# A change to a kernel

A Trainium2 kernel in Tile for eight cores. Each change is traced through the code before it is run; then its result is given, and at the end why.

## The inputs

From the reference program:

~~~python
kernel_name = 'mk_prb_d1_jaxref_r4_4adf6a'
~~~

The reference program's inputs, by name, type and shape, before any split over the cores:

~~~text
L0_attn_x: bfloat16 [1, 2048, 512]
L0_attn_x_q: bfloat16 [1, 1, 512]
L0_attn_x_k: bfloat16 [1, 1, 512]
L0_attn_x_v: bfloat16 [1, 1, 512]
L0_attn_Wq: bfloat16 [512, 512]
L0_attn_Wk: bfloat16 [512, 512]
L0_attn_Wv: bfloat16 [512, 512]
L0_attn_emb0: bfloat16 [1, 1, 512]
L0_attn_emb1: bfloat16 [1, 1, 512]
L0_ffn_Wr: bfloat16 [64, 512]
L0_ffn_router_bias: bfloat16 [64]
L0_ffn_affinity: bfloat16 [64, 4]
L0_ffn_te_W1: bfloat16 [256, 512]
L0_ffn_te_b1: bfloat16 [256]
L0_ffn_te_W2: bfloat16 [4, 256]
L0_ffn_te_b2: bfloat16 [4]
L0_ffn_Wg: bfloat16 [64, 512, 128]
L0_ffn_Wu: bfloat16 [64, 512, 128]
L0_ffn_Wd: bfloat16 [64, 128, 512]
L0_ffn_Sg: bfloat16 [2, 512, 512]
L0_ffn_Su: bfloat16 [2, 512, 512]
L0_ffn_Sd: bfloat16 [2, 512, 512]
~~~

## The kernel

This version passes the check below. Parts that the changes do not touch are left out, as marked.

~~~python
import numpy as np
import ml_dtypes
import concourse.bass as bass
from concourse import mybir
from concourse.kernels.custom_comms.mesh import (
    tile_mesh_allgather_device,
    tile_mesh_alltoall_device,
)
BF = mybir.dt.bfloat16
F32 = mybir.dt.float32
I32 = mybir.dt.int32
U32 = mybir.dt.uint32
ALU = mybir.AluOpType
ACTF = mybir.ActivationFunctionType
AX = mybir.AxisListType
ALL = [list(range(8))]
NT = 20
NTS = 16
CAP = 152
RH = 8 * CAP
NX = NT - 8
T = 2048
TH = 0.001
def input_shard_spec():
    return {"L0_attn_x": (None, ("core_a", "core_b", "hbm"), None)}
def kernel(tc, ins, outs):
# ... lines 27 to 32 left out
    rows = lambda a: np.tile(np.asarray(a, dtype=np.float64)[None, :], (128, 1))
# ... lines 34 to 46 left out
    def build(parts, dt):
        off, o = {}, 0
        for n, a in parts:
            off[n] = (o, a.shape[1])
            o += a.shape[1]
        return off, np.concatenate([a for _, a in parts], 1).astype(dt)
# ... lines 53 to 58 left out
    xn_own_d = nc.dram_tensor("xn_own_d", [256, 512], BF)
    ret_d = nc.dram_tensor("ret_d", [2 * RH, 512], BF)
    xn_all_d = ret_d[0:T, :]
    rcv_d = [nc.dram_tensor(f"rcv{i}_d", [RH + 16, 512], BF) for i in range(2)]
    from contextlib import ExitStack
    with ExitStack() as st:
        cst = st.enter_context(tc.tile_pool(name="cst", bufs=1))
        wk = st.enter_context(tc.tile_pool(name="wk", bufs=2))
        ps = st.enter_context(tc.tile_pool(name="ps", bufs=1, space=bass.MemoryType.PSUM))
        def ps1(tag, shape, dt=F32):
            return ps.tile(list(shape), dt, tag=tag, bufs=2 if tag in "Sgy" else 1, name="ps" + tag)
        def psS(shape=(128, 512), dt=F32):
            return ps1("S", shape, dt)
        turn = [0]
        def psR(shape=(128, 512), dt=F32):
            turn[0] += 1
            return ps1("Sg"[turn[0] % 2], shape, dt)
        ET = mybir.EngineType
        with tc.manual_schedule():
            def after(dma, ev):
                tc.add_manual_dep(getattr(dma, "ins", dma), getattr(ev, "ins", ev).name, mybir.DependencyInfo(mybir.DependencyClass.Sync, mybir.DependencyReason.DATA), reason="keep the DMA rings short")
            cbt = cst.tile(list(cb.shape), BF, name="cbt")
            cft = cst.tile(list(cf.shape), F32, name="cft")
            B = lambda n: cbt[:, offb[n][0]:offb[n][0] + offb[n][1]]
            C = lambda n: cft[:, offf[n][0]:offf[n][0] + offf[n][1]]
            xo = cst.tile([128, 2, 512], BF, name="xo")
            Wr_n = cst.tile([64, 512], BF, name="Wr_n")
            te1_n = cst.tile([128, 2, 512], BF, name="te1_n")
            te2_n = cst.tile([4, 256], BF, name="te2_n")
            aff = cst.tile([128, 64, 4], BF, name="aff")
            b1 = cst.tile([128, 2], BF, name="b1")
            b2 = cst.tile([128, 4], BF, name="b2")
            rb = cst.tile([128, 64], BF, name="rb")
            bef = cst.tile([1, 1024], BF, name="bef")
            ownm = cst.tile([128, 16], F32, name="ownm")
            mix = cst.tile([128, 3, 4], BF, name="mix")
            wn = {c: cst.tile([128, 4, 512], BF, name="wn" + c) for c in "qkv"}
            def load_wn(c):
                return nc.sync.dma_start(out=wn[c][:], in_=ins["L0_attn_W" + c][:, :].rearrange("(o p) d -> p o d", p=128))
# ... lines 98 to 109 left out
            kbt = cst.tile([65, T], BF, name="kbt")
            qb = cst.tile([65, T], BF, name="qb")
            va = cst.tile([128, 16, 65], BF, name="va")
            zero = cst.tile([128, 512], BF, name="zero")
# ... lines 114 to 118 left out
            warm = cst.tile([1, 2], F32, name="warm")
            nc.gpsimd.memset(warm[:], 0.0)
            nc.scalar.activation(warm[:, 0:1], warm[:, 0:1], ACTF.Gelu)
            bs = cst.tile([128, 2, 6], F32, name="bs")
            mv = cst.tile([128, 2, 2], F32, name="mv")
# ... lines 124 to 127 left out
            rs = cst.tile([128, 2], F32, name="rs")
            ve = cst.tile([128, 2], F32, name="ve")
            nc.vector.tensor_scalar(ve[:], mv[:, :, 1], 1e-5, None, op0=ALU.add)
            mh = cst.tile([128, 2], F32, name="mh")
            nc.gpsimd.memset(mh[:], -0.5)
            nc.gpsimd.tensor_tensor(rs[:], ve[:], mh[:], op=ALU.pow)
            xn = cst.tile([128, 2, 512], BF, name="xn")
            for i in range(2):
                nc.vector.tensor_scalar(xn[:, i, :], xo[:, i, :], mv[:, i, 0:1], rs[:, i:i + 1], op0=ALU.subtract, op1=ALU.mult)
            xT = cst.tile([128, 4, 256], BF, name="xT")
            pt = ps1("t", [128, 4, 256], BF)
            for k in range(4):
                for i in range(2):
                    nc.tensor.transpose(pt[:, k, i * 128:(i + 1) * 128], xo[:, i, k * 128:(k + 1) * 128], identb)
            nc.scalar.copy(xT[:], pt[:])
            pw = ps1("o", [128, 4, 64], BF)
            for k in range(4):
                nc.tensor.transpose(pw[:, k, :], Wr_n[:, k * 128:(k + 1) * 128], identb[0:64, 0:64])
            WrT = cst.tile([128, 4, 64], BF, name="WrT")
            nc.vector.tensor_copy(WrT[:], pw[:])
            te1T = cst.tile([128, 4, 256], BF, name="te1T")
            pt3 = psS((128, 4, 256), BF)
            for k in range(4):
                for o in range(2):
                    nc.tensor.transpose(pt3[:, k, o * 128:(o + 1) * 128], te1_n[:, o, k * 128:(k + 1) * 128], identb)
            nc.scalar.copy(te1T[:], pt3[:])
            pt4 = ps1("y", [128, 2, 4], BF)
            for o in range(2):
                nc.tensor.transpose(pt4[:, o, :], te2_n[:, o * 128:(o + 1) * 128], identb[0:4, 0:4])
            te2T = cst.tile([128, 2, 4], F32, name="te2T")
            nc.vector.tensor_copy(te2T[:], pt4[:])
            pm = ps1("y", [128, 8])
            for k in range(4):
                for i in range(2):
# ... lines 162 to 164 left out
            xms = cst.tile([128, 8], F32, name="xms")
            ev_xms = nc.vector.tensor_copy(xms[:], pm[:])
            xma = cst.tile([128, 8, 8], F32, name="xma")
# ... lines 168 to 173 left out
            emb = cst.tile([128, 2, 512], BF, name="emb")
            embh = cst.tile([128, 2, 64], BF, name="embh")
# ... lines 176 to 178 left out
            WgS = cst.tile([128, 2, 8, 4, 128], BF, name="WgS")
            WdS = cst.tile([128, 8, 512], BF, name="WdS")
            Sgu = cst.tile([128, 2, 2, 4, 512], BF, name="Sgu", tag="big0")
            Sg, Su = Sgu[:, 0], Sgu[:, 1]
            Sd = cst.tile([128, 2, 4, 512], BF, name="Sd")
            def load_w(w, h):
                nmn = ("Wg", "Wu")[w]
                return nc.sync.dma_start(out=WgS[:, w, h * 4:h * 4 + 4].rearrange("p e k f -> p e (k f)"), in_=ins["L0_ffn_" + nmn][bass.ds(pid * 8 + h * 4, 4), :, :].rearrange("e (p k) f -> p e (k f)", k=4))
            def load_d(h):
                return nc.sync.dma_start(out=WdS[:, h * 4:h * 4 + 4], in_=ins["L0_ffn_Wd"][bass.ds(pid * 8 + h * 4, 4), :, :].rearrange("e f d -> f e d"))
            def load_s(tl, nmn, i):
                return nc.sync.dma_start(out=tl[:, i], in_=ins["L0_ffn_" + nmn][i].rearrange("(k p) d -> p k d", p=128))
            tile_mesh_allgather_device(tc, xn_all_d, xn_own_d[:, :], replica_groups=ALL)
            load_s(Sg, "Sg", 0)
            xnT = cst.tile([128, 4, 257], BF, name="xnT")
# ... lines 194 to 198 left out
            mixf = cst.tile([128, 3, 4], F32, name="mixf")
            nc.vector.tensor_copy(mixf[:], mix[:])
            D = cst.tile([128, 4, 256], BF, name="D")
            inT = cst.tile([128, 3, 4, 256], BF, name="inT")
            def mixin(ci):
                for k in range(4):
                    nc.scalar.activation(inT[:, ci, k, :], D[:, k, :], ACTF.Copy, scale=mixf[:, ci, k:k + 1])
            def mixadd(ci):
                nc.vector.tensor_add(inT[:, ci, :, :], inT[:, ci, :, :], xnT[:, :, 1:257])
            wT = {c: cst.tile([128, 4, 512], BF, name=f"wT{c}") for c in "qkv"}
            def wtrans(c, hs=(0, 1), eng=None):
                for h in hs:
                    ptw = psR((128, 2, 512), BF)
                    for k in range(2):
                        for o in range(4):
                            nc.tensor.transpose(ptw[:, k, o * 128:(o + 1) * 128], wn[c][:, o, (2 * h + k) * 128:(2 * h + k + 1) * 128], identb)
                    (eng or nc.scalar.copy)(wT[c][:, 2 * h:2 * h + 2, :], ptw[:])
            pr = ps1("o", [128, 3, 64])
            for k in range(4):
                nc.tensor.matmul(pr[:, 2, :], B("ones"), WrT[:, k, :], start=(k == 0), stop=(k == 3))
# ... lines 219 to 221 left out
            cs = cst.tile([128, 64], F32, name="cs")
            nc.vector.tensor_copy(cs[:], pr[:, 2, :])
            Lraw = cst.tile([128, 2, 64], F32, name="Lraw")
            nm = cst.tile([128, 2], F32, name="nm")
            nc.vector.tensor_scalar(nm[:], mv[:, :, 0], -1.0, None, op0=ALU.mult)
            for i in range(2):
                tmp = wk.tile([128, 64], F32, name="tmpl")
                nc.vector.scalar_tensor_tensor(tmp[:], cs[:], nm[:, i:i + 1], pr[:, i, :], op0=ALU.mult, op1=ALU.add)
                nc.vector.tensor_scalar(Lraw[:, i, :], tmp[:], rs[:, i:i + 1], None, op0=ALU.mult)
            LBr = cst.tile([128, 2, 64], F32, name="LBr")
            bc2 = lambda ap: ap.unsqueeze(1).to_broadcast([128, 2, 64])
            nc.vector.tensor_tensor(LBr[:], Lraw[:], bc2(rb[:]), op=ALU.add)
            wtrans("q", (0,))
            xmT = cst.tile([128, 4], F32, name="xmT")
            nc.vector.tensor_reduce(out=xmT[:], in_=xma[:, :, 0:4].rearrange("p r k -> p k r"), axis=AX.X, op=ALU.add)
            xmh = cst.tile([128, 2, 4], BF, name="xmh")
            nc.vector.tensor_copy(xmh[:, 0, :], xmT[:])
            nc.vector.tensor_sub(xmh[:, 1, :], xmT[:], xmh[:, 0, :])
            prv = cst.tile([128, 4, 8], F32, name="prv")
# ... lines 241 to 243 left out
            nc.vector.tensor_sub(D[:], xnT[:, :, 0:256], xnT[:, :, 1:257])
            ph = ps1("t", [128, 2])
            for o in range(2):
                for k in range(4):
                    for w in range(2):
                        nc.tensor.matmul(ph[:, o:o + 1], te1T[:, k, o * 128:(o + 1) * 128], xmh[:, w, k:k + 1], start=(k == 0 and w == 0), stop=(k == 3 and w == 1))
            h1 = cst.tile([128, 2, 128], F32, name="h1")
            for o in range(2):
                nc.scalar.activation(h1[:, o, :], ph[:, o:o + 1].to_broadcast([128, 128]), ACTF.Gelu, bias=b1[:, o:o + 1], scale=1.0 / T)
            wtrans("q", (1,))
            pz = ps1("t", [128, 4])
            for o in range(2):
                nc.tensor.matmul(pz[:], h1[:, o, :], te2T[:, o, :], start=(o == 0), stop=(o == 1))
            nc.scalar.activation(warm[:, 1:2], warm[:, 1:2], ACTF.Exp)
            z = cst.tile([128, 4], F32, name="z")
            ev_z = nc.vector.tensor_add(z[:], pz[:], b2[:])
            zm = cst.tile([128, 4], F32, name="zm")
# ... lines 261 to 269 left out
            dom = cst.tile([128, 64], F32, name="dom")
            daf = cst.tile([128, 64, 4], F32, name="daf")
            nc.vector.tensor_tensor(daf[:], aff[:], z[:].unsqueeze(1).to_broadcast([128, 64, 4]), op=ALU.mult)
            nc.vector.tensor_reduce(out=dom[:], in_=daf[:], axis=AX.X, op=ALU.add)
            qks = cst.tile([128, 8, 256], BF, name="qks")
            qks4 = qks[:].rearrange("p (m two) t -> p two m t", two=2)
            def qk(ci, c, hs=None):
                for h in (range(2) if hs is None else hs):
                    pq = psR((128, 2, 256))
                    for m in range(2):
                        for k in range(4):
                            nc.tensor.matmul(pq[:, m, :], wT[c][:, k, (2 * h + m) * 128:(2 * h + m + 1) * 128], inT[:, ci, k, :], start=(k == 0), stop=(k == 3))
                    for two in range(2):
                        nc.scalar.copy(qks4[ci * 64:(ci + 1) * 64, two, 2 * h:2 * h + 2], pq[two * 64:(two + 1) * 64])
            LB = cst.tile([128, 2, 64], F32, name="LB")
            nc.vector.tensor_tensor(LB[:], LBr[:], bc2(dom[:]), op=ALU.add)
            v8 = cst.tile([128, 2, 8], F32, name="v8")
            rep = cst.tile([128, 2, 64], F32, name="rep")
# ... lines 288 to 292 left out
            M = cst.tile([128, 2, 64], BF, name="M")
            nc.vector.tensor_tensor(M[:], LB[:], rep[:], op=ALU.is_gt)
            pk = ps1("y", [128, 6, 64])
            for i in range(2):
                nc.tensor.matmul(pk[:, 0, :], B("ones"), M[:, i, :], start=(i == 0), stop=(i == 1))
            cown = cst.tile([1, 64], BF, name="cown")
            nc.scalar.copy(cown[:], pk[0:1, 0, :])
            mixadd(0)
            embm = cst.tile([128, 512], F32, name="embm")
            base = cst.tile([128, 2, 512], F32, name="base")
            cnt = cst.tile([1, 8, 64], BF, name="cnt")
# ... lines 304 to 308 left out
            nc.tensor.matmul(pk[:, 1, :], B("ustr"), M[:, 0, :], start=True, stop=True)
            nc.tensor.matmul(pk[:, 2, :], B("ones"), M[:, 0, :], start=True, stop=False)
            nc.tensor.matmul(pk[:, 2, :], B("ustr"), M[:, 1, :], start=False, stop=True)
            nc.tensor.matmul(pk[:, 3, :], B("ustr"), M[:, 1, :], start=True, stop=True)
            for i in range(2):
                nc.tensor.matmul(pk[:, 4 + i, :], B("ones"), M[:, i, :], start=True, stop=True)
            pb = ps1("t", [128, 2, 64])
            inc = cst.tile([128, 2, 64], BF, name="inc")
            Mf = M[:].rearrange("p i e -> p (i e)")
            incf = inc[:].rearrange("p i e -> p (i e)")
            nc.vector.tensor_tensor_scan(incf, B("rm64"), Mf, 0.0, op0=ALU.mult, op1=ALU.add)
            rk = cst.tile([128, 5, 64], F32, name="rk")
# ... lines 321 to 333 left out
            A = cst.tile([128, 8, 256], BF, name="A", tag="te1T")
            tile_mesh_alltoall_device(tc, A[:], qks[:], "R p S t -> S p R t", replica_groups=ALL)
            loc = cst.tile([128, 2, 64], F32, name="loc")
            nc.vector.tensor_tensor_scan(loc[:].rearrange("p i e -> p (i e)"), B("rm8"), rk[:, 3:5, :].rearrange("p i e -> p (i e)"), 0.0, op0=ALU.mult, op1=ALU.add)
            nc.vector.tensor_sub(loc[:], loc[:], rk[:, 3:5, :])
            Qp = cst.tile([128, 2, 64], F32, name="Qp")
            nc.vector.tensor_tensor(Qp[:], rk[:, 0:3:2, :], loc[:], op=ALU.add)
            nc.vector.tensor_scalar(Qp[:], Qp[:], 255.0, None, op0=ALU.min)
            def pick(dst, src):
                for i in range(2):
                    for j in range(4):
                        junk = wk.tile([128, 64], F32, name="junk", bufs=4)
                        nc.vector.scalar_tensor_tensor(junk[:], inc[:, i, :], float(j + 1), src[:, i, :], op0=ALU.is_equal, op1=ALU.mult, accum_out=dst[:, i * 4 + j:i * 4 + j + 1])
            w8 = lambda n, dt=F32: cst.tile([128, 8], dt, name=n)
            nti = cst.tile([128, 2, 64], I32, name="nti")
# ... lines 349 to 351 left out
            ntx = cst.tile([128, 64], F32, name="ntx")
            nc.vector.tensor_scalar(ntx[:], nti[:, 1, :], -1.0, 0.0, op0=ALU.add, op1=ALU.max)
            gr = cst.tile([128, 2, 64], F32, name="gr")
            nc.vector.tensor_tensor(gr[:], rk[:, 0:2, :], bc2(pb[:, 0, :]), op=ALU.add)
            Xi = cst.tile([128, 64], F32, name="Xi")
            nc.vector.tensor_tensor_scan(Xi[:], B("rm8")[:, 0:64], ntx[:], 0.0, op0=ALU.mult, op1=ALU.add)
            dd = cst.tile([128, 64], F32, name="dd")
# ... lines 359 to 361 left out
            tt = cst.tile([128, 2, 64], F32, name="tt")
# ... lines 363 to 369 left out
            pji = cst.tile([128, 4, 8], I32, name="pji")
# ... lines 371 to 374 left out
            hl = cst.tile([128, 3, 8], F32, name="hl")
# ... lines 376 to 379 left out
            hb = cst.tile([128, 2, 8], BF, name="hb")
            nc.vector.tensor_copy(hb[:], hl[:, 1:3, :])
            shg = cst.tile([128, 8, 256], BF, name="shg", tag="wTk")
            shu = cst.tile([128, 8, 2, 256], BF, name="shu")
            def shared_in(m):
                pg = psR((128, 2, 256))
                for w, tl in ((0, Sg), (1, Su)):
                    for k in range(4):
                        nc.tensor.matmul(pg[:, w, :], tl[:, m // 4, k, (m % 4) * 128:(m % 4 + 1) * 128], xnT[:, k, 1:257], start=(k == 0), stop=(k == 3))
                nc.scalar.activation(shg[:, m, :], pg[:, 0, :], ACTF.Tanh, scale=0.5)
                nc.scalar.copy(shu[:, m], pg[:])
            after(load_d(0), ev_hl)
            oh0 = cst.tile([128, 8, 128], BF, name="oh0", tag="xn")
            oh = cst.tile([128, 2, 8, 128], BF, name="oh")
            hoh = cst.tile([128, 8, 8 * NT], BF, name="hoh", tag="bef")
            ptb = ps1("o", [128, 2, 8 * NT])
            b8 = lambda ap, n: ap.unsqueeze(2).to_broadcast([128, 8, n])
            nc.vector.tensor_tensor(oh0[:], B("iota128").unsqueeze(1).to_broadcast([128, 8, 128]), b8(hb[:, 0, :], 128), op=ALU.is_equal)
            for c in range(5):
# ... lines 399 to 412 left out
            tb = cst.tile([128, 8, 2, NT], BF, name="tb")
            ev_tb = nc.vector.tensor_copy(tb[:].rearrange("p s w n -> p w s n"), ptb[:].rearrange("p w (s n) -> p w s n", s=8))
            rt = cst.tile([128, 8, 2, NT], BF, name="rt")
            tile_mesh_alltoall_device(tc, rt[:].rearrange("p r v n -> p r (v n)"), tb[:].rearrange("p s v n -> p s (v n)"), "R p S f -> S p R f", replica_groups=ALL)
            Af = A[:].rearrange("p r t -> p (r t)")
            hold = cst.tile([128, T], BF, name="hold", tag="wnq")
            up = cst.tile([128, T], BF, name="up", tag="wnk")
# ... lines 420 to 422 left out
            wn_ = lambda n, dt=F32: cst.tile([128, NT], dt, name=n)
            nz = cst.tile([128, 8, NT], F32, name="nz")
            ev_nz = nc.vector.scalar_tensor_tensor(nz[:], rt[:, :, 0, :], 0.0, C("src256").unsqueeze(2).to_broadcast([128, 8, NT]), op0=ALU.not_equal, op1=ALU.mult)
            so, s1, s2, ab = wn_("so"), wn_("s1"), wn_("s2"), wn_("ab")
            nc.vector.tensor_reduce(out=so[:], in_=nz[:].rearrange("p r n -> p n r"), axis=AX.X, op=ALU.add)
            nc.vector.tensor_reduce(out=s1[:], in_=rt[:, :, 0, :].rearrange("p r n -> p n r"), axis=AX.X, op=ALU.add)
            nc.vector.tensor_scalar(ab[:], s1[:], -1.0, 0.0, op0=ALU.add, op1=ALU.max)
            gidx, sidx = wn_("gidx", I32), wn_("sidx", I32)
            ev_g = nc.vector.tensor_tensor(gidx[:], ab[:], so[:], op=ALU.add)
            after(load_w(0, 1), ev_tb)
            load_w(1, 1)
            vs = cst.tile([128, 2, 512], BF, name="vs", tag="xT")
            for i in range(2):
                pv_ = psR()
                for k in range(4):
                    nc.tensor.matmul(pv_[:], inT[:, 2, k, i * 128:(i + 1) * 128], wT["v"][:, k, :], start=(k == 0), stop=(k == 3))
                nc.scalar.activation(vs[:, i, :], pv_[:], ACTF.Tanh, scale=0.5)
            xgs = []
            for s in range(NTS):
                xg = cst.tile([128, 512], BF, name=f"xg{s}")
                ev = nc.gpsimd.indirect_dma_start(out=xg[:], out_offset=None, in_=ret_d[:, :], in_offset=bass.IndirectOffsetOnAxis(ap=gidx[:, s:s + 1], axis=0))
                xgs.append(xg)
                if s == 2:
                    tile_mesh_alltoall_device(tc, va[:].rearrange("p (r i) f -> p r i f", i=2)[:, :, :, 0:64], vs[:], "R p i (S f) -> S p R i f", replica_groups=ALL)
                late = {2: lambda: load_s(Sg, "Sg", 1), 4: lambda: load_s(Su, "Su", 1), 6: lambda: load_d(1), 12: lambda: load_s(Sd, "Sd", 0), 14: lambda: load_s(Sd, "Sd", 1)}
                if s in late:
                    after(late[s](), ev)
            bits = cst.tile([128, T], BF, name="bits", tag="oh")
            for s in range(NTS, NT):
                xgs.append(cst.tile([128, 512], BF, name=f"xg{s}"))
            nc.vector.tensor_tensor_scan(bits[:], up[:], hold[:], -0.5, op0=ALU.max, op1=ALU.min)
            Xo = cst.tile([128, 8, 8], F32, name="Xo")
            Xow = w8("Xow")
            tec = cst.tile([128, NX, 8], F32, name="tec")
            tef = cst.tile([128, NX], F32, name="tef")
            xti = cst.tile([1, 1], I32, name="xti")
            tei = cst.tile([128, NX], I32, name="tei")
            def extra_experts():
                nc.vector.tensor_tensor(Xo[:], Xi[:].rearrange("p (c e) -> p e c", c=8), ownm[:, 0:8].unsqueeze(1).to_broadcast([128, 8, 8]), op=ALU.mult)
                nc.vector.tensor_reduce(out=Xow[:], in_=Xo[:], axis=AX.X, op=ALU.add)
                nc.vector.tensor_tensor(tec[:], C("iotx").unsqueeze(2).to_broadcast([128, NX, 8]), Xow[:].unsqueeze(1).to_broadcast([128, NX, 8]), op=ALU.is_ge)
                nc.vector.tensor_reduce(out=tef[:], in_=tec[:], axis=AX.X, op=ALU.add)
                nc.vector.tensor_scalar(xti[:], Xow[0:1, 7:8], float(NTS - 8), None, op0=ALU.is_gt)
                nc.vector.tensor_scalar(tei[:], tef[:], 7.0, None, op0=ALU.min)
            fst = {}
            def fT(s0, eng, mid=None):
                pair = (s0, s0 + 1)
                ptx = ps1("t", [128, 2, 4, 128], BF)
                xgT = [wk.tile([128, 4, 128], BF, name=f"xgT{b}", bufs=2) for b in range(2)]
                for b, s in enumerate(pair):
                    xgk = xgs[s][:].rearrange("s (p k) -> s k p", k=4)
                    for k in range(4):
                        nc.tensor.transpose(ptx[:, b, k, :], xgk[:, k, :], identb)
                    if mid:
                        eng(xgT[b][:], ptx[:, b])
                        if b == 0:
                            mid()
                if not mid:
                    for b in range(2):
                        eng(xgT[b][:], ptx[:, b])
                fst[s0] = xgT
            def fG(s0):
                pair = (s0, s0 + 1)
                xgT = fst[s0]
                pg = ps1("g", [128, 2, 2, 128])
                wdv = {}
                for b, s in enumerate(pair):
                    if s < 8:
                        wgv = lambda w, k: WgS[:, w, s, k, :]
                        wdv[s] = WdS[:, s, :]
                    else:
                        ev = xev[s - 8]
                        wgv = lambda w, k: WgS[:, w, bass.ds(ev, 1), k, :].rearrange("p a f -> p (a f)")
                        wdv[s] = WdS[:, bass.ds(ev, 1), :].rearrange("p a d -> p (a d)")
                    for w in range(2):
                        for k in range(4):
                            nc.tensor.matmul(pg[:, w, b, :], wgv(w, k), xgT[b][:, k, :], start=(k == 0), stop=(k == 3))
                th = wk.tile([128, 2, 128], F32, name="the", bufs=3)
                nc.scalar.activation(th[:], pg[:, 0], ACTF.Tanh, scale=0.5)
                fst[s0] = (pg, th, wdv)
            def fH(s0):
                pg, th, wdv = fst[s0]
                nc.vector.scalar_tensor_tensor(th[:], th[:], 1.0, pg[:, 0], op0=ALU.add, op1=ALU.mult)
                hT = wk.tile([128, 2, 128], BF, name="hT", bufs=3)
                nc.vector.tensor_tensor(hT[:], th[:], pg[:, 1], op=ALU.mult)
                fst[s0] = (hT, wdv)
            def fY(s0, eng):
                pair = (s0, s0 + 1)
                hT, wdv = fst[s0]
                py = [ps1("y", [128, 512]) for b in range(2)]
                ye = [wk.tile([128, 512], BF, name=f"ye{b}", bufs=3) for b in range(2)]
                for b, s in enumerate(pair):
                    nc.tensor.matmul(py[b][:], hT[:, b, :], wdv[s], start=True, stop=True)
                for b, s in enumerate(pair):
                    (nc.scalar.copy if b else eng)(ye[b][:], py[b][:])
                fst[s0] = ye
            def fS(s0):
                ye = fst[s0]
                for b, s in enumerate((s0, s0 + 1)):
                    ins_ = nc.gpsimd.indirect_dma_start(out=ret_d[:, :], out_offset=bass.IndirectOffsetOnAxis(ap=sidx[:, s:s + 1], axis=0), in_=ye[b][:], in_offset=None, bounds_check=2 * RH - 1, oob_is_err=False)
                    ins_ = getattr(ins_, "ins", ins_)
                    if s:
                        tc.declare_no_dep(ins_, group="ret", reason="the slots of different tiles return to different rows")
                    tc.add_to_no_dep_group("ret", ins_)
            qt = qb[:].rearrange("p (g b i q) -> p g b i q", g=2, b=4, i=2)
            atts = [cst.tile([128, 8, 64], BF, name=f"att{i}") for i in range(2)]
            def score(i, g, jt):
                b0 = max(0, -((8 * g + i - jt) // 2))
                w = 512 - b0 * 128
                diag = 8 * g + 2 * b0 + i == jt
                pS = psR() if i else psS()
                nc.tensor.matmul(pS[:, 0:w], kbt[:, jt * 128:(jt + 1) * 128], qt[:, g, b0:4, i, :], start=True, stop=not diag)
                if diag:
                    nc.tensor.matmul(pS[:, 0:128], identb, B("neg"), start=False, stop=True)
                Pt = wk.tile([128, 512], BF, name="Pt", bufs=5)
                nc.scalar.activation(Pt[:, 0:w], pS[:, 0:w], ACTF.Exp, scale=4.0)
                return Pt, b0 * 128, w
            def value(i, g, jt, po, sc):
                Pt, lo, w = sc
                nc.tensor.matmul(po[:, lo:512], va[:, jt, :], Pt[:, 0:w], start=(jt == 0), stop=(jt == 8 * g + 6 + i))
            def norm_a(po):
                oT = wk.tile([65, 512], BF, name="oT")
                nc.vector.tensor_copy(oT[:], po[:])
                return oT
            lastn = [None]
            def norm_b(i, g, oT):
                pot = psS((128, 4, 66), BF)
                for b in range(4):
                    nc.tensor.transpose(pot[:, b, 0:65], oT[:, b * 128:(b + 1) * 128], identb[0:65, 0:65])
                rd = wk.tile([128, 4], F32, name="rd")
                nc.vector.reciprocal(rd[:], pot[:, :, 64])
                nc.vector.tensor_scalar(rd[:], rd[:], 0.5, None, op0=ALU.mult)
                for b in range(4):
                    lastn[0] = nc.vector.scalar_tensor_tensor(atts[i][:, g * 4 + b, :], pot[:, b, 0:64], rd[:, b:b + 1], dE[:], op0=ALU.mult, op1=ALU.mult)
            def attention(i):
                pend, tail = [], []
                for _ in range(1):
                    for g in range(2):
                        po = ps1("o", [65, 512])
                        for jt in range(8 * g + 7 + i):
                            pend.append((i, g, jt, po, score(i, g, jt)))
# ... lines 564 to 580 left out
            units = [attention(i) for i in range(2)]
            def att_(n, i=0):
                for _ in range(n):
                    next(units[i], None)
            V_ = nc.vector.tensor_copy
            A_ = nc.scalar.copy
            hsT = cst.tile([128, 8, 256], BF, name="hsT", tag="wTq")
            def shared_h(m):
                nc.vector.scalar_tensor_tensor(hsT[:, m:m + 2, :], shg[:, m:m + 2, :], 1.0, shu[:, m:m + 2, 0, :], op0=ALU.add, op1=ALU.mult)
                nc.vector.tensor_tensor(hsT[:, m:m + 2, :], hsT[:, m:m + 2, :], shu[:, m:m + 2, 1, :], op=ALU.mult)
            shared_in(2)
            fT(0, A_, lambda: shared_in(3))
            nc.vector.tensor_copy(kbt[0:64, :], bits[64:128, :])
            nc.vector.tensor_copy(qb[0:64, :], bits[0:64, :])
            extra_experts()
            fG(0)
            fT(2, V_)
            fH(0)
            att_(1)
            fG(2)
            fT(4, V_)
            att_(1)
            fY(0, V_)
            xv = nc.values_load(xti[0:1, 0:1], engines=[ET.Pool], min_val=0, max_val=1)
            with tc.If(xv > 0):
# ... lines 606 to 609 left out
            neg_ = wn_("neg_")
            nc.vector.tensor_scalar(neg_[:], ab[:], 128.0, float(RH), op0=ALU.is_ge, op1=ALU.mult)
            nc.vector.tensor_add(s2[:], s2[:], neg_[:])
            pad_ = wn_("pad_")
            nc.vector.tensor_scalar(pad_[:], s1[:], 0.0, 100000.0, op0=ALU.is_equal, op1=ALU.mult)
            nc.vector.tensor_add(sidx[:], s2[:], pad_[:])
            fH(2)
            dE = cst.tile([128, 64], F32, name="dE")
            nc.vector.tensor_tensor(dE[:], embh[:, 1, :], embh[:, 0, :], op=ALU.subtract)
            am = cst.tile([128, 2], F32, name="am")
            amb = cst.tile([128, 512], I32, name="amb", tag="te1T")
            def bits_max():
                bi = bits[:].bitcast(I32)
                nc.vector.tensor_tensor(amb[:], bi[:, 0:512], bi[:, 512:1024], op=ALU.bitwise_or)
                for w in (256, 128):
                    nc.vector.tensor_tensor(amb[:, 0:w], amb[:, 0:w], amb[:, w:2 * w], op=ALU.bitwise_or)
                nc.vector.tensor_reduce(out=am[:, 1:2], in_=amb[:, 0:128].bitcast(BF), axis=AX.X, op=ALU.max, apply_absolute_value=True)
            hm = cst.tile([128, 2, 8], I32, name="hm")
            ovf = w8("ovf")
            def ovf_bits():
                nc.vector.tensor_scalar(hm[:, 0, :], pji[:, 1, :], 63, None, op0=ALU.bitwise_and)
                nc.vector.tensor_scalar(hm[:, 1, :], pji[:, 1, :], 6, None, op0=ALU.arith_shift_right)
                nc.vector.tensor_scalar(ovf[:], hm[:, 0, :], float(NT), None, op0=ALU.is_ge)
                nc.vector.tensor_tensor(ovf[:], ovf[:], ovq[:], op=ALU.max)
                nc.vector.tensor_scalar(ovf[:], ovf[:], 1.0, None, op0=ALU.min)
            L = cst.tile([128, 2, 64], F32, name="L")
            nmx = cst.tile([128, 2, 4], F32, name="nmx")
            E = cst.tile([128, 2, 64], F32, name="E")
            sE = cst.tile([128, 2, 64], F32, name="sE")
            wj = w8("wj")
            def weights_a():
                nc.vector.tensor_tensor(L[:], Lraw[:], bc2(dom[:]), op=ALU.add)
                nc.vector.tensor_reduce(out=nmx[:, :, 0], in_=L[:], axis=AX.X, op=ALU.max, negate=True)
                for i in range(2):
                    nc.scalar.activation(E[:, i, :], L[:, i, :], ACTF.Exp, bias=nmx[:, i, 0:1], accum_out=nmx[:, i, 1:2])
                    nc.vector.scalar_tensor_tensor(sE[:, i, :], E[:, i, :], 1.0, M[:, i, :], op0=ALU.mult, op1=ALU.mult, accum_out=nmx[:, i, 2:3])
            bad = cst.tile([128, 3], BF, name="bad")
            def bad_a():
                nc.vector.tensor_reduce(out=am[:, 0:1], in_=ovf[:], axis=AX.X, op=ALU.max)
                nc.vector.tensor_scalar(am[:, 1:2], am[:, 1:2], 0.5, 1.0, op0=ALU.is_le, op1=ALU.subtract)
                nc.vector.tensor_copy(bad[:, 0:1], am[:, 0:1])
                nc.vector.tensor_scalar(bad[:, 1:2], am[:, 1:2], -1.0, None, op0=ALU.mult)
                nc.vector.tensor_scalar(bad[:, 2:3], Xow[:, 7:8], float(NTS - 8), None, op0=ALU.is_gt)
            badi = cst.tile([1, 4], I32, name="badi")
            def bad_b():
                pbad = ps1("t", [1, 3])
                nc.tensor.matmul(pbad[:], B("ones")[:, 0:1], bad[:], start=True, stop=True)
                nc.vector.tensor_scalar(badi[:, 0:3], pbad[:], 0.0, None, op0=ALU.is_gt)
                with nc.allow_low_precision("flags"):
                    nc.vector.tensor_reduce(out=badi[:, 3:4], in_=pbad[:, 0:2], axis=AX.X, op=ALU.max)
            nov, rrow = w8("nov"), w8("rrow")
            rri = w8("rri", I32)
            dg = cst.tile([128, 8, 128], BF, name="dg", tag="xn")
            def weights_c():
                nc.vector.scalar_tensor_tensor(nmx[:, :, 3], nmx[:, :, 1], 1e-8, nmx[:, :, 2], op0=ALU.mult, op1=ALU.add)
                nc.vector.reciprocal(nmx[:, :, 3], nmx[:, :, 3])
                nc.vector.scalar_tensor_tensor(rrow[:], hm[:, 1, :], float(CAP), hl[:, 2, :], op0=ALU.mult, op1=ALU.add)
                nc.vector.tensor_scalar(nov[:], ovf[:], -1.0, 1.0, op0=ALU.mult, op1=ALU.add)
                for i in range(2):
                    nc.vector.scalar_tensor_tensor(wj[:, i * 4:i * 4 + 4], wj[:, i * 4:i * 4 + 4], nmx[:, i, 3:4], nov[:, i * 4:i * 4 + 4], op0=ALU.mult, op1=ALU.mult)
                nc.vector.scalar_tensor_tensor(rrow[:], ovf[:], 16384.0, rrow[:], op0=ALU.mult, op1=ALU.add)
                nc.vector.tensor_scalar(rri[:], rrow[:], float(RH), None, op0=ALU.min)
            def diag_w():
                for c in range(8):
                    nc.vector.tensor_scalar(dg[:, c, :], identb, wj[:, c:c + 1], None, op0=ALU.mult)
            def weights_b(i):
                for j in range(4):
                    junk = wk.tile([128, 64], F32, name="junk", bufs=4)
                    nc.vector.scalar_tensor_tensor(junk[:], inc[:, i, :], float(j + 1), sE[:, i, :], op0=ALU.is_equal, op1=ALU.mult, accum_out=wj[:, i * 4 + j:i * 4 + j + 1])
            ex = {
                1: lambda: shared_h(0),
                2: lambda: shared_h(2),
                3: lambda: weights_a(),
                4: lambda: (weights_b(0), shared_h(4)),
                5: lambda: (weights_b(1), bits_max()),
                6: lambda: (shared_h(6), bad_a()),
                7: lambda: bad_b(),
            }
            _, xev = nc.values_load_multi_w_load_instructions(tei[0:1, 0:NTS - 8], engines=[ET.PE], min_val=0, max_val=7, skip_runtime_bounds_check_because="tei counts the experts already passed, at least 0, and is clamped to 7")
            fS(0)
            ovf_bits()
            att_(1)
            shared_in(4)
            att_(1)
            for k in range(1, 8):
                s0 = 2 * k
                if k < 6:
                    fT(s0 + 4, V_)
                att_(1)
                ex[k]()
                if k < 7:
                    fG(s0 + 2)
                if k in (1, 2, 3):
                    shared_in(4 + k)
                else:
                    att_(1)
                fY(s0, V_)
                fS(s0)
                if k < 7:
                    fH(s0 + 2)
                att_(1)
            FIVE = [ET.PE, ET.Activation, ET.DVE, ET.SP, ET.Pool]
            bt = nc.values_load(badi[0:1, 2:3], engines=FIVE, min_val=0, max_val=1)
            with tc.If(bt > 0):
                _, xe2 = nc.values_load_multi_w_load_instructions(tei[0:1, NTS - 8:NX], engines=[ET.PE], min_val=0, max_val=7, skip_runtime_bounds_check_because="tei counts the experts already passed, at least 0, and is clamped to 7")
                xev = list(xev) + list(xe2)
                for s in range(NTS, NT, 2):
                    fT(s, V_)
                    fG(s)
                    fH(s)
                    fY(s, V_)
                    fS(s)
            pfs = {}
            def shared_mm(i, tag):
                pf = pfs[i] = ps1(tag, [128, 512])
                for m in range(8):
                    nc.tensor.matmul(pf[:], hsT[:, m, i * 128:(i + 1) * 128], Sd[:, m // 4, m % 4, :], start=(m == 0), stop=False)
            att_(1)
            shared_mm(0, "t")
            att_(100)
            bv = nc.values_load(badi[0:1, 3:4], engines=FIVE, min_val=0, max_val=128)
            with tc.If(bv > 0):
                bq = nc.values_load(badi[0:1, 1:2], engines=FIVE, min_val=0, max_val=1)
                with tc.If(bq > 0):
                    wm = cst.tile([128, 2, 4096], BF, name="wm", tag="big0")
                    mx = cst.tile([128, 4], F32, name="mx")
                    ml = cst.tile([128, 65], BF, name="ml")
                    nc.vector.memset(ml[:], 0.0)
                    nc.vector.memset(wm[:, 0, 0:1920], 0.0)
                    nc.vector.memset(wm[:, 0, 2048:4096], -30000.0)
                    nc.vector.memset(wm[:, 1, 0:1920], -30000.0)
                    nc.vector.memset(wm[:, 1, 2048:4096], 0.0)
                    nc.vector.tensor_copy(wm[:, 1, 1920:2048], B("neg"))
                    pS = psS()
                    nc.tensor.matmul(pS[:, 0:128], B("neg"), identb, start=True, stop=True)
                    nc.vector.tensor_copy(wm[:, 0, 1920:2048], pS[:, 0:128])
                    with tc.For_i(0, 16) as ft_:
                        for c in range(4):
                            pS = psS()
                            nc.tensor.matmul(pS[:], qb[0:64, bass.ds(ft_ * 128, 128)], kbt[0:64, c * 512:c * 512 + 512], start=True, stop=False)
                            nc.tensor.matmul(pS[:], identb, wm[:, 0, bass.ds((15 - ft_) * 128 + c * 512, 512)], start=False, stop=True)
                            nc.vector.tensor_reduce(out=mx[:, c:c + 1], in_=pS[:], axis=AX.X, op=ALU.max)
                        nc.vector.tensor_reduce(out=ml[:, 64:65], in_=mx[:], axis=AX.X, op=ALU.max, negate=True)
                        pS = psS()
                        nc.tensor.matmul(pS[0:65, 0:128], ml[:], identb, start=True, stop=True)
                        nc.vector.tensor_copy(qb[64:65, bass.ds(ft_ * 128, 128)], pS[64:65, 0:128])
                    pof = [ps1(n, [65, 512]) for n in "oy"]
                    for g in range(2):
                        nc.tensor.matmul(pof[g][:], va[:, 0, :], zero[:], start=True, stop=False)
                    with tc.For_i(0, 15) as fj:
                        for g in range(2):
                            pS = psS()
                            nc.tensor.matmul(pS[:], kbt[:, bass.ds(fj * 128, 128)], qt[:, g, :, 0, :], start=True, stop=False)
                            nc.tensor.matmul(pS[:], identb, wm[:, 1, bass.ds((8 * g + 15 - fj) * 128, 1024)].rearrange("p (b two q) -> p b two q", two=2, q=128)[:, :, 0, :], start=False, stop=True)
                            Pt = wk.tile([128, 512], BF, name="Pt", bufs=5)
                            nc.scalar.activation(Pt[:], pS[:], ACTF.Exp, scale=4.0)
                            nc.tensor.matmul(pof[g][:], va[:, bass.ds(fj, 1), :].rearrange("p a f -> p (a f)"), Pt[:], start=False, stop=False)
                    for g in range(2):
                        nc.tensor.matmul(pof[g][:], va[:, 0, :], zero[:], start=False, stop=True)
                        norm_b(0, g, norm_a(pof[g]))
                bo = nc.values_load(badi[0:1, 0:1], engines=FIVE, min_val=0, max_val=1)
                with tc.If(bo > 0):
                    fbt = cst.tile([128, 1792], BF, name="fbt", tag="wnq")
                    fw = fbt[:, 0:1024].rearrange("p (w k f) -> p w k f", w=2, k=4)
                    fd = fbt[:, 1024:1536]
                    fh = fbt[:, 1536:1792]
                    fL = cst.tile([128, 2, 64], F32, name="fL")
                    fE = cst.tile([128, 2, 64], F32, name="fE")
                    fn = cst.tile([128, 2, 4], F32, name="fn")
                    fo = cst.tile([128, 2, 64], F32, name="fo")
# ... lines 780 to 793 left out
                    ft = cst.tile([128, 256], F32, name="ft")
                    with tc.For_i(0, 64) as fe:
                        for w, nmn in ((0, "Wg"), (1, "Wu")):
                            nc.sync.dma_start(out=fw[:, w], in_=ins["L0_ffn_" + nmn][bass.ds(fe, 1), :, :].rearrange("e (k p) f -> p (e k) f", p=128))
                        nc.sync.dma_start(out=fd, in_=ins["L0_ffn_Wd"][bass.ds(fe, 1), :, :].rearrange("e f d -> f (e d)"))
                        pS = psS((128, 2, 256))
                        for w in range(2):
                            for k in range(4):
# ... lines 802 to 805 left out
                        for i in range(2):
                            pS = psS()
                            nc.tensor.matmul(pS[:], fh[:, i * 128:(i + 1) * 128], fd, start=True, stop=True)
                            nc.vector.scalar_tensor_tensor(base[:, i, :], pS[:], fE[:, i, bass.ds(fe, 1)], base[:, i, :], op0=ALU.mult, op1=ALU.add)
            weights_c()
            diag_w()
            atr = [cst.tile([128, 8, 64], BF, name=f"atr{i}") for i in range(2)]
            rgs = []
            rcv = [rcv_d[i][0:RH, :] for i in range(2)]
            def fetch(i):
                for c in range(4 * i, 4 * i + 4):
                    rg = cst.tile([128, 512], BF, name=f"rg{c}", tag=f"xg{c}")
                    nc.gpsimd.indirect_dma_start(out=rg[:], out_offset=None, in_=rcv_d[i][:, :], in_offset=bass.IndirectOffsetOnAxis(ap=rri[:, c:c + 1], axis=0))
                    rgs.append(rg)
            with tc.collective(replica_groups=ALL, shared_outs=rcv + [atr[0][:]], sems=3) as cc:
                back = lambda i: cc.remote_dma_broadcast_einops(rcv[i], ret_d[i * RH:(i + 1) * RH, :], remote_sem=cc.sems[i], rearrange="R (S q) d -> S (R q) d", sizes={"q": CAP})
                inc0 = back(0)
                inca = cc.remote_dma_broadcast_einops(atr[0][:], atts[0][:], remote_sem=cc.sems[2], rearrange="R P S F -> S P R F")
                inc1 = back(1)
                cc.wait_inc(cc.sems[0], inc0, acquire=[rcv[0]])
                fetch(0)
                cc.wait_inc(cc.sems[2], inca, acquire=[atr[0][:]])
                cc.wait_inc(cc.sems[1], inc1, acquire=[rcv[1]])
                fetch(1)
            ga = cst.tile([128, 2, 2, 8, 256], BF, name="ga", tag="big0")
            gv = [[ga[:, i, h] for h in range(2)] for i in range(2)]
            outv = out[0].rearrange("(r i p) d -> p i r d", p=128, i=2)
            ev_fin = [None]
            def base_add(i):
                nc.vector.tensor_add(base[:, i, :], base[:, i, :], atr[i][:].rearrange("p r f -> p (r f)"))
            def combine(i):
                pf = pfs[i]
                for j in range(4):
                    c = i * 4 + j
                    nc.tensor.matmul(pf[:], dg[:, c, :], rgs[c][:], start=False, stop=(j == 3))
                fin = cst.tile([128, 512], BF, name=f"fin{i}")
                ev_fin[0] = nc.vector.scalar_tensor_tensor(fin[:], pf[:], 0.5, base[:, i, :], op0=ALU.mult, op1=ALU.add)
                return fin
            def send(cc, i, fin):
                for h in range(2):
                    cc.remote_dma_broadcast_einops(gv[i][h], fin[:, h * 256:(h + 1) * 256], remote_sem=cc.sems[2 * i + h], repeat="R p d -> S p R d")
            def store(cc, i, h, ev=None):
                cc.wait_inc(cc.sems[2 * i + h], 16, acquire=[gv[i][h]])
                dma = nc.sync.dma_start(out=outv[:, i, :, h * 256:(h + 1) * 256], in_=gv[i][h])
                if ev is not None:
                    after(dma, ev)
            att_(8, 1)
            shared_mm(1, "y")
            base_add(0)
            att_(4, 1)
            fin0 = combine(0)
            att_(100, 1)
            with tc.collective(replica_groups=ALL, shared_outs=gv[0] + gv[1] + [atr[1][:]], sems=5) as cc:
                send(cc, 0, fin0)
                inc1 = cc.remote_dma_broadcast_einops(atr[1][:], atts[1][:], remote_sem=cc.sems[4], rearrange="R P S F -> S P R F")
                store(cc, 0, 0, lastn[0])
                cc.wait_inc(cc.sems[4], inc1, acquire=[atr[1][:]])
                base_add(1)
                fin1 = combine(1)
                send(cc, 1, fin1)
                store(cc, 0, 1, ev_fin[0])
                for h in range(2):
                    store(cc, 1, h)
~~~

## The check

Each version is built for the chip and then run in the instruction-level simulator with its race detector on. The run must end, and the outputs must be finite and agree with the reference within bounds. A version can fail by a data race, a semaphore race, a deadlock, NaN or inf, wrong values, a read of memory that it has not written, or a refusal by the build. The simulator fills memory that was never written with NaN and refuses most reads of bytes that still belong to an earlier tile. Tile gives a tile its slot at its first write; tiles of one tag take their slots in the order in which the code first writes them, while other ready work may be reordered; a deadlock over slots is found when the kernel is built.

## Change 1, to the kernel above

~~~diff
--- before.py
+++ after.py
@@ -465,9 +465,9 @@
                 nc.vector.tensor_scalar(xti[:], Xow[0:1, 7:8], float(NTS - 8), None, op0=ALU.is_gt)
                 nc.vector.tensor_scalar(tei[:], tef[:], 7.0, None, op0=ALU.min)
             fst = {}
-            def fT(s0, eng, mid=None):
+            def fT(s0, eng, mid=None, tag="t"):
                 pair = (s0, s0 + 1)
-                ptx = ps1("t", [128, 2, 4, 128], BF)
+                ptx = ps1(tag, [128, 2, 4, 128], BF)
                 xgT = [wk.tile([128, 4, 128], BF, name=f"xgT{b}", bufs=2) for b in range(2)]
                 for b, s in enumerate(pair):
                     xgk = xgs[s][:].rearrange("s (p k) -> s k p", k=4)
@@ -652,7 +652,7 @@
                 nc.vector.tensor_scalar(bad[:, 2:3], Xow[:, 7:8], float(NTS - 8), None, op0=ALU.is_gt)
             badi = cst.tile([1, 4], I32, name="badi")
             def bad_b():
-                pbad = ps1("t", [1, 3])
+                pbad = psS((1, 3))
                 nc.tensor.matmul(pbad[:], B("ones")[:, 0:1], bad[:], start=True, stop=True)
                 nc.vector.tensor_scalar(badi[:, 0:3], pbad[:], 0.0, None, op0=ALU.is_gt)
                 with nc.allow_low_precision("flags"):
@@ -679,53 +679,61 @@
             ex = {
                 1: lambda: shared_h(0),
                 2: lambda: shared_h(2),
-                3: lambda: weights_a(),
-                4: lambda: (weights_b(0), shared_h(4)),
-                5: lambda: (weights_b(1), bits_max()),
-                6: lambda: (shared_h(6), bad_a()),
-                7: lambda: bad_b(),
+                3: lambda: (weights_a(), bits_max()),
+                4: lambda: shared_h(4),
+                5: lambda: shared_h(6),
             }
+            pfs = {}
+            def shared_mm(i, tag):
+                pf = pfs[i] = ps1(tag, [128, 512])
+                for m in range(8):
+                    nc.tensor.matmul(pf[:], hsT[:, m, i * 128:(i + 1) * 128], Sd[:, m // 4, m % 4, :], start=(m == 0), stop=False)
             _, xev = nc.values_load_multi_w_load_instructions(tei[0:1, 0:NTS - 8], engines=[ET.PE], min_val=0, max_val=7, skip_runtime_bounds_check_because="tei counts the experts already passed, at least 0, and is clamped to 7")
             fS(0)
             ovf_bits()
             att_(1)
             shared_in(4)
             att_(1)
-            for k in range(1, 8):
+            for k in range(1, 6):
                 s0 = 2 * k
-                if k < 6:
-                    fT(s0 + 4, V_)
+                fT(s0 + 4, V_)
                 att_(1)
                 ex[k]()
-                if k < 7:
-                    fG(s0 + 2)
+                fG(s0 + 2)
                 if k in (1, 2, 3):
                     shared_in(4 + k)
                 else:
                     att_(1)
                 fY(s0, V_)
                 fS(s0)
-                if k < 7:
-                    fH(s0 + 2)
+                fH(s0 + 2)
                 att_(1)
+            att_(1)
+            fG(14)
+            fH(14)
+            fY(12, V_)
+            fS(12)
+            att_(1)
+            fY(14, V_)
+            fS(14)
+            bad_a()
+            bad_b()
+            shared_mm(0, "t")
+            weights_b(0)
+            weights_b(1)
             FIVE = [ET.PE, ET.Activation, ET.DVE, ET.SP, ET.Pool]
             bt = nc.values_load(badi[0:1, 2:3], engines=FIVE, min_val=0, max_val=1)
             with tc.If(bt > 0):
                 _, xe2 = nc.values_load_multi_w_load_instructions(tei[0:1, NTS - 8:NX], engines=[ET.PE], min_val=0, max_val=7, skip_runtime_bounds_check_because="tei counts the experts already passed, at least 0, and is clamped to 7")
                 xev = list(xev) + list(xe2)
                 for s in range(NTS, NT, 2):
-                    fT(s, V_)
+                    fT(s, V_, None, "S")
                     fG(s)
                     fH(s)
                     fY(s, V_)
                     fS(s)
-            pfs = {}
-            def shared_mm(i, tag):
-                pf = pfs[i] = ps1(tag, [128, 512])
-                for m in range(8):
-                    nc.tensor.matmul(pf[:], hsT[:, m, i * 128:(i + 1) * 128], Sd[:, m // 4, m % 4, :], start=(m == 0), stop=False)
-            att_(1)
-            shared_mm(0, "t")
+            att_(5)
+            shared_mm(1, "y")
             att_(100)
             bv = nc.values_load(badi[0:1, 3:4], engines=FIVE, min_val=0, max_val=128)
             with tc.If(bv > 0):
@@ -849,10 +857,8 @@
                 dma = nc.sync.dma_start(out=outv[:, i, :, h * 256:(h + 1) * 256], in_=gv[i][h])
                 if ev is not None:
                     after(dma, ev)
-            att_(8, 1)
-            shared_mm(1, "y")
+            att_(14, 1)
             base_add(0)
-            att_(4, 1)
             fin0 = combine(0)
             att_(100, 1)
             with tc.collective(replica_groups=ALL, shared_outs=gv[0] + gv[1] + [atr[1][:]], sems=5) as cc:
~~~

### Trace

1. The diff, hunk by hunk.
 - `fT` gains a `tag` argument, default "t", used for `ptx`, 128 x 2 KiB of PSUM.
 - `bad_b`: `pbad` moves from tag "t" to tag "S", shape (1, 3).
 - `ex`: `bits_max` moves to k=3. `shared_h(4)` stands alone at k=4 and `shared_h(6)` moves to k=5. `weights_b`, `bad_a` and `bad_b` leave the table.
 - `pfs` and `shared_mm` are defined earlier.
 - The loop runs k=1..5. The trips for slots 12 and 14 are written out, then `bad_a()`, `bad_b()`, `shared_mm(0, "t")`, `weights_b(0)`, `weights_b(1)`.
 - In `tc.If(bt > 0)`, `fT` takes tag "S". After it come `att_(5)`, `shared_mm(1, "y")` and `att_(100)`.
 - The tail has `att_(14, 1)` in place of 8 + 4 trips, and no `shared_mm(1, "y")` there.

2. PSUM budget. `bufs=2 if tag in "Sgy" else 1` gives S, g and y two slots each, t and o one each: 8 banks, all of PSUM. The diff adds no tag. `ptx` is 2·4·128·2 = 2048 bytes, one bank under S as under t. `pbad` is 12 bytes. `ps1("S", ...)` is a legal call, and `psS((1, 3))` passes shape first. `fT(s, V_, None, "S")` matches `(s0, eng, mid, tag)`, and `fT(0, A_, lambda: ...)` still binds `mid`.

3. The pipeline by hand. Before the loop: fT(0), fG(0), fT(2), fH(0), fG(2), fT(4), fY(0), fH(2).
 - k=1: fT(6), fG(4), fY(2), fH(4).
 - k=3: fT(10), fG(8), fY(6), fH(8).
 - k=5: fT(14), fG(12), fY(10), fH(12).
 - After: fG(14), fH(14), fY(12), fS(12), fY(14), fS(14).

 `fst[14]` is the xgT list when fG(14) reads it and a (pg, th, wdv) triple when fH(14) does; `fst[12]` is (hT, wdv) at fY(12). Every slot pair 0..14 passes each stage once.

4. Do the rotating tiles of this pipeline stall? xgT has two buffers per name. fT(14) in k=5 needs the buffer of pair 10, last read by fG(10) in k=4, which is earlier. hT has three, with pairs 12 and 14 alive together at most. The "g" slot of fG(14) is released by `fH(14)`, the next FFN call, so at most one stays busy. "y" pairs: fY(12) and fY(14) both need two slots, and the second waits for the copies `eng(ye[b]...)` and `nc.scalar.copy`, issued before it in program order. No wait points forward.

5. Who owns "t" after `shared_mm(0, "t")`? `pfs[0]` opens an accumulation with `stop=False` and lives until `combine(0)`. A later "t" tile in between would be a slot deadlock. Printed candidates: `fT` in the bt block, now on S; `bad_b`, on S and earlier anyway. The fallback blocks print `psS` and `"oy"`. The last earlier occupant is `ptx` of fT(14), freed by `eng(xgT[b][:], ptx[:, b])` in k=5. Nothing printed contends for that slot.

6. Who owns "y" after `shared_mm(1, "y")`? `pfs[1]` now spans the bv block, where `pof = [ps1(n, [65, 512]) for n in "oy"]` asks for one y. There are two slots: `pfs[1]` in one, `pof[1]` in the other; both users of the preceding fY are copied out. `norm_b` takes `psS`. Lines 564 to 580 (end of attention) and 780 to 793 are left out, so a "y" use there cannot be judged; every printed use fits.

7. Does "o" fit? `pof[0]` needs it free. `att_(100)` precedes the block and exhausts unit 0, and unit 1 begins with `att_(14, 1)` after it. The order is kept.

8. Tag "S" between attention pieces. `score` writes pS and issues the `Exp` that reads it in the same call, so an S slot never stays pending over an `att_` boundary because of a score. Pending values hold Pt and po instead. `pbad` is read at once by `tensor_scalar` and `tensor_reduce`, so the two S slots keep turning. Within the bt block each `ptx` is freed by the two V_ copies following it.

9. Accumulation bits. Could another start clear the bits of `pfs[0]` or `pfs[1]`? The Trainium skill's PSUM page puts the clear at one 2 KiB bank times the written quadrants. `pfs[0]` and `pfs[1]` fill a bank each and no live tile shares it, so transposes into S and starts in g, o or the other y bank leave them alone. `combine` continues with `start=False` and closes with `stop=(j == 3)`.

10. Inputs of `shared_mm`. hsT columns need m=0..7: `shared_h(0), (2), (4), (6)` at k=1, 2, 4, 5. `shared_in(4)` runs before the loop, and 5, 6, 7 at k=1, 2, 3, so shg and shu 4..7 exist before k=4 and k=5. `Sd` is loaded by `load_s(Sd, "Sd", 0/1)` in the earlier slot loop; the tile dependency makes the matmul wait for it.

11. The flags. `bad_a` reads `ovf` (from `ovf_bits()` before the loop), `am[:, 1:2]` (from `bits_max`, k=3) and `Xow` (from `extra_experts()`). `bad_b` then writes all four badi columns before `nc.values_load(badi[0:1, 2:3], ...)`. The `tensor_reduce` keeps its `allow_low_precision`. Does `amb` on tag "te1T" come too early? Its predecessor A is consumed for `up` and `hold`, feeding the scan that writes `bits`, which `bits_max` reads; so A is finished with first.

12. The weights. `weights_b(0/1)` read `sE` and `inc`; `sE` is written by `weights_a` at k=3. They write all eight `wj` columns before `weights_c()` scales them. The junk tile rotates over four buffers on one engine. No earlier reader of `wj` is printed.

13. Attention counts. Unit 0 gets a different spread, but `att_(100)` drains it before `atts[0]` is sent. `dE` is set before the loop, ahead of any `norm_b` (which needs group 0's 7 scores done). Unit 1 gets 14 trips, then `att_(100, 1)` finishes it before `atts[1]` is sent and before `lastn[0]` is passed to `store`. Neither collective's semaphores nor waits change.

14. Weighing. No fault follows from the printed lines. The riskiest new holding is `pfs[1]` in "y" across the fallback block; `bufs=2 if tag in "Sgy"` leaves the second slot for `pof[1]`. Next is `pfs[0]` in "t" across the bt block, closed by `fT(s, V_, None, "S")`. The forecast is a pass, with some doubt left for the unprinted lines.

Verdict before the run: it passes the check (chance of passing: 87 in 100).

### Result

The version passed the check.

## Why change 1 passed

A near version deadlocked:

~~~text
concourse.bass_interp.DeadlockException: Deadlock detected!
Tile pst_1488 (needed by I-1478, BassTileConditionalBlock from kernel.py::726) is waiting for a slot of tag 't' of pool 'ps' (bufs=1); all of that tag's slots are held by pst_1439.
If the tiles on a line above must be live at the same time, raise bufs= for their tag or give some of them another tag.
Core 0, ins I-1587, InstMatmult from kernel.py::534 deadlocked waiting for instruction I-1478, BassTileConditionalBlock from kernel.py::726 to start in instruction I-1587
Core 0, ins I-1589, InstActivation from kernel.py::538 deadlocked waiting for instruction I-1587, InstMatmult from kernel.py::534 to complete in instruction I-1589
[cut]
~~~

From that version to this one:

~~~diff
--- before.py
+++ after.py
@@ -466,7 +466,7 @@
                 nc.vector.tensor_scalar(tei[:], tef[:], 7.0, None, op0=ALU.min)
             fst = {}
-            def fT(s0, eng, mid=None):
+            def fT(s0, eng, mid=None, tag="t"):
                 pair = (s0, s0 + 1)
-                ptx = ps1("t", [128, 2, 4, 128], BF)
+                ptx = ps1(tag, [128, 2, 4, 128], BF)
                 xgT = [wk.tile([128, 4, 128], BF, name=f"xgT{b}", bufs=2) for b in range(2)]
                 for b, s in enumerate(pair):
@@ -728,5 +728,5 @@
                 xev = list(xev) + list(xe2)
                 for s in range(NTS, NT, 2):
-                    fT(s, V_)
+                    fT(s, V_, None, "S")
                     fG(s)
                     fH(s)
~~~

The easiest place to break is tag "t", which has one slot because `bufs=2 if tag in "Sgy" else 1` leaves it out. The change moves `shared_mm(0, "t")` ahead of `with tc.If(bt > 0):`. Its matmuls end with `stop=False`, and `pfs[0]` is read last in `combine(0)`, far below that block. Any "t" tile first written in between would wait for a slot that is freed only later.

The conditional block writes such a tile: `fT` allocates `ptx`. Whether `bt` is true does not matter, since slots are assigned when the kernel is built and the arm is built either way. `fT(s, V_, None, "S")` moves this `ptx` to tag S, whose tiles are read and freed promptly.

The near version still has `fT(s, V_)` there. Its message fits: tile pst_1488, needed by a BassTileConditionalBlock, waits for tag 't' (bufs=1), held by pst_1439. The block's line, 726, is `with tc.If(bt > 0):`, two lines above line 728, where the second hunk starts. The message names the tiles only by number, but the only printed "t" tile still open there is `pfs[0]`, so that is pst_1439. The matmul and activation listed next wait behind that block. `pbad`, a "t" tile before the change, is on S in both versions and is read before `shared_mm(0, "t")` anyway.

On a chip. No chip run of this version is shown, and a pass in the simulator leaves that open.

The trace in hindsight. The forecast was right. Step 5 decided it: it names `pfs[0]` as the holder of "t" until `combine(0)` and `fT` in the bt block as the contender, now on S. Step 14 ranks that hold second, behind "y"; the near version's run shows that "t" was the place that broke. The lists in step 3 are incomplete: they leave out `fS(0)`, which also stands before the loop, and the `fS(s0)` of each trip; nothing follows from it. Steps 6 and 13 lean on left-out attention lines; the pass settles the step 6 doubt about a "y" use there for the build.

To carry over. When an accumulation left open with `stop=False` in a one-slot tag is moved ahead of a conditional block, check every tile of that tag first written between it and its last reader, inside arms the run may never take too.
